# A change to a kernel

A Trainium2 kernel in raw Bass. Each change is traced through the code before it is run; then its result is given, and at the end why.

## The inputs

The reference program's inputs, by name, type and shape:

~~~text
dense_ctx: float32 [512, 16]
ids: int32 [512, 32]
tbl_0: float32 [1000, 128]
tbl_1: float32 [1250, 128]
tbl_2: float32 [1250, 128]
tbl_3: float32 [125000, 128]
tbl_4: float32 [12500, 128]
tbl_5: float32 [1000, 128]
tbl_6: float32 [12500, 128]
tbl_7: float32 [12500, 128]
tbl_8: float32 [12500, 128]
tbl_9: float32 [12500, 128]
tbl_10: float32 [1250, 128]
tbl_11: float32 [1000, 128]
tbl_12: float32 [1000, 128]
tbl_13: float32 [1000, 128]
tbl_14: float32 [1250, 128]
tbl_15: float32 [12500, 128]
tbl_16: float32 [1250, 128]
tbl_17: float32 [1250, 128]
tbl_18: float32 [1250, 128]
tbl_19: float32 [12500, 128]
tbl_20: float32 [12500, 128]
tbl_21: float32 [1000, 128]
tbl_22: float32 [1000, 128]
tbl_23: float32 [1000, 128]
tbl_24: float32 [1250, 128]
tbl_25: float32 [1250, 128]
tbl_26: float32 [1000, 128]
tbl_27: float32 [1000, 128]
tbl_28: float32 [1000, 128]
tbl_29: float32 [1250, 128]
tbl_30: float32 [1250, 128]
tbl_31: float32 [1250, 128]
W_top1: float32 [512, 512]
b_top1: float32 [512]
W_top2: float32 [512, 256]
b_top2: float32 [256]
W_top3: float32 [256, 1]
~~~

## The kernel

This version passes the check below.

~~~python
import concourse.bass as bass
from concourse import mybir
from contextlib import ExitStack
P = 128
B, F, D = 512, 32, 128
ROWS = [1000, 1250, 1250, 125000, 12500, 1000, 12500, 12500, 12500, 12500, 1250, 1000, 1000, 1000,
        1250, 12500, 1250, 1250, 1250, 12500, 12500, 1000, 1000, 1000, 1250, 1250, 1000, 1000,
        1000, 1250, 1250, 1250]
PICK = 14
PICKED = sorted(range(F), key=lambda f: (ROWS[f], f))[:PICK]
GATHERED = [f for f in range(F) if f not in PICKED]
SLOTS = GATHERED + PICKED
GF = len(GATHERED)
KR = [-(-ROWS[f] // P) for f in PICKED]
KRMAX = max(KR)
CHUNK0 = [sum(KR[:t]) for t in range(PICK + 1)]
STEPS = sorted(set(KR))
PIECE = 2
PIECES0 = KR[0] // PIECE
LOW_CUT, HOT_CUT = [4, 4, 2], [3]
def cut(k, sizes):
    at = [0]
    while at[-1] < k:
        at.append(min(k, at[-1] + sizes[min(len(at), len(sizes)) - 1]))
    return list(zip(at[:-1], at[1:]))
LOWS = [cut(KR[0], [PIECE])] + [cut(k, LOW_CUT) for k in KR[1:]]
LOW0 = [sum(len(p) for p in LOWS[:t]) for t in range(PICK + 1)]
BY_ACT = [2, 2, 2, 2, 2, 2, 2, 2, 2, 2, 2, 3, 3, 3]
TWOS = -(-PICK // 2)
ACT0 = [sum(BY_ACT[:t]) for t in range(PICK + 1)]
ACT_K0 = [KR[0] - BY_ACT[0]] + [0] * (PICK - 1)
DVE_K0 = [0] + BY_ACT[1:]
GRP, BLK = 64, 128
GROUPS, BLOCKS = B // GRP, B // BLK
TB, SUB = 4, 32
MORE = GF - 4 * TB
BANKS = 1 + BLK // SUB
NB = BLOCKS * BANKS
TILES = [TB if k % BANKS else MORE for k in range(NB)]
TILE0 = [sum(TILES[:k]) for k in range(NB + 1)]
TURNED = PICK - 1
TABLES_HELD, IDS_HELD, HOT, AWAY, ROWS_HELD = 3, 4, 16, 8, 4
CTX = 16
PAIR_K = 16
PC = F * PAIR_K // P
H1, H2 = 512, 256
N1, N2 = H1 // P, H2 // P
PARTS = [(0, 2), (2, 3), (3, 4)]
def build(nc, row_ids, pick_ids, tables, picked, context, w1, w2, small, y):
    f32, f32r, i32, i16 = mybir.dt.float32, mybir.dt.float32r, mybir.dt.int32, mybir.dt.int16
    ALU = mybir.AluOpType
    ACT = mybir.ActivationFunctionType
    ctx = ExitStack()
    with ctx:
        def sb(name, shape, dt):
            return ctx.enter_context(nc.sbuf_tensor(name, shape, dt))
        def pb(name):
            return ctx.enter_context(nc.psum_tensor(name, [P, B], f32))
        def sem(name):
            return ctx.enter_context(nc.semaphore(name))
        ident = sb("ident", [P, P], f32)
        id_sb = sb("id_sb", [P, 2, TILE0[NB]], i32)
        row_no = sb("row_no", [P, TILE0[NB]], i32)
        rows = sb("rows", [P, ROWS_HELD, TB, D], f32)
        emb = sb("emb", [P, B, F], f32)
        own_row_i = sb("own_row_i", [P, len(STEPS), KRMAX], i32)
        less_row = sb("less_row", [P, len(STEPS), KRMAX], f32)
        pick_id = sb("pick_id", [P, IDS_HELD, B], i16)
        home = sb("home", [P, 2, 2 * F, BLK // 4], f32)
        table = home[:, :, :, :].rearrange("p i c g -> p (i c g)")[:, 0:TABLES_HELD * KRMAX * D].rearrange(
            "p (t n) -> p t n", t=TABLES_HELD)
        high = sb("high", [P, TABLES_HELD, KRMAX * D], f32r)
        low = sb("low", [P, TABLES_HELD, KRMAX * D], f32r)
        onehot = sb("onehot", [P, HOT, B], f32r)
        away = sb("away", [P, AWAY, B], mybir.dt.float16)
        dot_sb = home
        pairs = sb("pairs", [P, BLOCKS, 4, PC, BLK // 4], f32)
        w1_sb = sb("w1_sb", [P, PC, H1], f32)
        w2_sb = sb("w2_sb", [P, N1, H2], f32)
        small_sb = sb("small_sb", [P, N1 + 2 * N2], f32)
        h1 = sb("h1", [P, N1, B], f32)
        h2 = sb("h2", [P, N2, B], f32)
        y_row = sb("y_row", [1, B], f32)
        b1 = small_sb[:, 0:N1]
        b2 = small_sb[:, N1:N1 + N2]
        w3 = small_sb[:, N1 + N2:N1 + 2 * N2]
        turn_ps = [pb(f"turn_ps{i}") for i in range(2)]
        free_ps = [pb(f"free_ps{i}") for i in range(2)]
        two_ps = [ctx.enter_context(nc.psum_tensor(f"two_ps{i}", [P, 2, B], f32)) for i in range(2)]
        pick_ps = [two_ps[(TWOS - 1) % 2][:, i, :] for i in range(2)]
        dot_ps = [free_ps, [two_ps[TWOS % 2][:, i, :] for i in range(2)]]
        own_ps = dot_ps[0][0][:, 0:len(STEPS) * KRMAX].rearrange("p (i k) -> p i k", k=KRMAX)
        h1_ps = [[pick_ps[r % 2][:, BLK * n:BLK * (n + 1)] for n in range(N1)] for r in range(BLOCKS - 1)]
        h1_ps += [[bank[:, 0:BLK] for bank in (turn_ps[0], turn_ps[1], dot_ps[0][1], dot_ps[1][0])]]
        h2_ps = [[dot_ps[0][0][:, 2 * BLK * n:2 * BLK * (n + 1)] for n in range(N2)],
                 [pick_ps[1][:, BLK * n:BLK * (n + 1)] for n in range(N2)],
                 [bank[:, 0:BLK] for bank in (dot_ps[1][1], dot_ps[0][0])]]
        y_ps = [pick_ps[0][0:1, 0:2 * BLK], pick_ps[0][0:1, 2 * BLK:3 * BLK], pick_ps[1][0:1, 0:BLK]]
        last_dot_ps = [dot_ps[1][1], dot_ps[0][1]]
        LAST = BLOCKS - 1
        dot_out = [nc.dram_tensor(f"dot_out{r}", (4, F * (F + 1), BLK // 4), f32).ap() for r in range(BLOCKS)]
        row_ids_in = sem("row_ids_in")
        pick_ids_in = [sem(f"pick_ids_in{t}") for t in range(PICK)]
        piece_in = [sem(f"piece_in{j}") for j in range(PIECES0)]
        table_in = [sem(f"table_in{t}") for t in range(PICK)]
        context_in = sem("context_in")
        weights_in = sem("weights_in")
        rows_in = [sem(f"rows_in{i}") for i in range(ROWS_HELD)]
        stored = sem("stored")
        ident_ready = sem("ident_ready")
        own_rows_made = sem("own_rows_made")
        own_row_ready = sem("own_row_ready")
        less_row_ready = sem("less_row_ready")
        row_no_ready = sem("row_no_ready")
        high_ready = sem("high_ready")
        low_ready = sem("low_ready")
        onehot_dve = sem("onehot_dve")
        away_ready = sem("away_ready")
        onehot_act = sem("onehot_act")
        picked_done = sem("picked_done")
        pick_emb_ready = sem("pick_emb_ready")
        turned = sem("turned")
        emb_ready = sem("emb_ready")
        last_emb_dve = sem("last_emb_dve")
        dots = sem("dots")
        dots_act = sem("dots_act")
        dots_dve = sem("dots_dve")
        dots_stored = [sem(f"dots_stored{r}") for r in range(BLOCKS)]
        pairs_in = [sem(f"pairs_in{r}") for r in range(BLOCKS)]
        h1_done = sem("h1_done")
        h1_act = sem("h1_act")
        h1_dve = sem("h1_dve")
        h2_done = sem("h2_done")
        h2_act = sem("h2_act")
        h2_dve = sem("h2_dve")
        y_done = sem("y_done")
        y_copied = sem("y_copied")
        def width(t):
            return KR[t] * D
        def by_dve(t):
            return CHUNK0[t] - ACT0[t]
        def samples(part):
            r0, r1 = PARTS[part]
            return slice(BLK * r0, BLK * r1)
        def copy_dots(copy, grp, j):
            at = GRP // 4 * (grp % 2) + GRP // 8 * j
            return copy(dot_sb[:, grp // 2 % 2, :, at:at + GRP // 8],
                        dot_ps[grp % 2][j][:, :].rearrange("p (g c) -> p c g", c=2 * F))
        def dots_store(queue, r, s):
            queue.dma_start(dot_out[r][s, 0:F * F, :].rearrange("(a j) g -> a j g", j=F),
                            dot_sb[32 * s:32 * s + 32, r % 2, F * (s % 2):F * (s % 2) + F, :]
                            ).then_inc(dots_stored[r], 16)
        def pairs_load(queue, r, q):
            skewed = dot_out[r].rearrange("s (a x) g -> a s x g", x=F + 1)
            queue.dma_start(pairs[32 * q:32 * q + 32, r, :, :, :].rearrange("a s c g -> a s (c g)"),
                            skewed[:, :, 1 + PC * q:1 + PC * (q + 1), :].rearrange("a s c g -> a s (c g)")
                            ).then_inc(pairs_in[r], 16)
        def copy_last_emb(copy, half):
            out = emb[:, B - SUB:B, 8 * half:8 * half + 8].rearrange("p b (i f) -> p i b f", i=TB // 2)
            return copy(out, turn_ps[(NB - 1 + half) % 2][:, 0:2 * P].rearrange("p (i b f) -> p i b f", i=TB // 2, f=4))
        def copy_last_dots(copy, half):
            at = BLK // 4 - GRP // 8 + GRP // 16 * half
            return copy(dot_sb[:, LAST % 2, :, at:at + GRP // 16],
                        last_dot_ps[half][:, 0:B // 2].rearrange("p (g c) -> p c g", c=2 * F))
        block = ctx.enter_context(nc.Block())
        @block.sync
        def _(sp):
            def ids_load(t):
                if t >= IDS_HELD:
                    sp.wait_ge(onehot_dve, by_dve(t - IDS_HELD + 1))
                    sp.wait_ge(away_ready, ACT0[t - IDS_HELD + 1])
                sp.dma_start(pick_id[:, t % IDS_HELD, :], pick_ids[:, t, :]).then_inc(pick_ids_in[t], 16)
            def table_load(t):
                if t >= TABLES_HELD:
                    sp.wait_ge(low_ready, LOW0[t - TABLES_HELD + 1])
                sp.dma_start(table[:, t % TABLES_HELD, 0:width(t)],
                             picked[P * CHUNK0[t]:P * CHUNK0[t + 1], :].rearrange("(p k) d -> p (k d)", k=KR[t])
                             ).then_inc(table_in[t], 16)
            sp.dma_start(id_sb[:, :, :], row_ids).then_inc(row_ids_in, 16)
            first = picked[0:P * KR[0], :].rearrange("(p k) d -> p (k d)", k=KR[0])
            n = PIECE * D
            for j in range(PIECES0):
                sp.dma_start(table[:, 0, n * j:n * (j + 1)], first[:, n * j:n * (j + 1)]).then_inc(piece_in[j], 16)
            table_load(1)
            for t in range(2, PICK):
                ids_load(t)
                table_load(t)
            for r in range(BLOCKS):
                sp.dma_start(dot_out[r][:, F * F:F * F + CTX, :], context[r]).then_inc(context_in, 16)
            sp.dma_start(small_sb[:, :], small).then_inc(weights_in, 16)
            for c in (0, 2):
                sp.dma_start(w1_sb[:, c:c + 2, :], w1[:, c:c + 2, :]).then_inc(weights_in, 16)
            sp.dma_start(w2_sb[:, :, :], w2.rearrange("(c p) n -> p c n", p=P)).then_inc(weights_in, 16)
            sp.wait_ge(context_in, 16 * BLOCKS)
            def block_out(r):
                sp.wait_ge(dots_act, 2 * r + 2 + (r == LAST))
                sp.wait_ge(dots_dve, 2 * r + 2)
                for s in mine(r):
                    dots_store(sp, r, s)
            def block_in(r):
                sp.wait_ge(dots_stored[r], 64)
                for q in mine(r):
                    pairs_load(sp, r, q)
            def mine(r):
                return range(4 if r == 2 else 2)
            block_out(0)
            block_in(0)
            block_out(1)
            block_in(1)
            block_out(2)
            block_in(2)
            block_out(LAST)
            block_in(LAST)
            sp.wait_ge(y_copied, 2)
            sp.dma_start(y.rearrange("b o -> o b"), y_row[:, :]).then_inc(stored, 16)
            sp.wait_ge(stored, 16)
        @block.gpsimd
        def _(pool):
            for i, k in enumerate(STEPS):
                pool.iota(own_row_i[:, i, 0:k], [[1, k]], base=0, channel_multiplier=k).then_inc(own_rows_made, 1)
            pool.memset(ident[:, :], 0.0).then_inc(ident_ready, 1)
            pool.wait_ge(ident_ready, 1)
            pool.affine_select(out=ident[:, :], in_=ident[:, :], compare_op=ALU.not_equal, fill=1.0,
                               base=0, pattern=[[-1, P]], channel_multiplier=1).then_inc(ident_ready, 1)
            pool.wait_ge(row_no_ready, 1)
            for k in range(NB):
                if k >= ROWS_HELD:
                    pool.wait_ge(turned, k - ROWS_HELD + 1)
                for i in range(TILES[k]):
                    c = TILE0[k] + i
                    pool.indirect_dma_start(
                        rows[:, k % ROWS_HELD, i, :], None, tables,
                        bass.IndirectOffsetOnAxis(ap=row_no[:, c:c + 1], axis=0)
                    ).then_inc(rows_in[k % ROWS_HELD], 16)
        @block.vector
        def _(dve):
            def split_low(t, a, b):
                at = t % TABLES_HELD
                dve.tensor_tensor(low[:, at, a:b], table[:, at, a:b], high[:, at, a:b],
                                  ALU.subtract).then_inc(low_ready, 1)
            def make_onehots(t, k0, k1):
                i, k = STEPS.index(KR[t]), k0
                while k < k1:
                    c = CHUNK0[t] + k
                    n = min(k1 - k, HOT - c % HOT)
                    if c + n > HOT:
                        dve.wait_ge(picked_done, c + n - HOT)
                    ids = pick_id[:, t % IDS_HELD, :].unsqueeze(1).broadcast_to([P, n, B])
                    own = own_ps[:, i, k:k + n].unsqueeze(2).broadcast_to([P, n, B])
                    dve.tensor_tensor(onehot[:, c % HOT:c % HOT + n, :], ids, own, ALU.is_equal).then_inc(onehot_dve, n)
                    k += n
            def relu(out, sums, bias, n):
                return dve.tensor_scalar(out, sums, bias[:, n:n + 1], 0.0, ALU.add, ALU.max)
            def dots_out(grp):
                dve.wait_ge(dots, 2 * grp + 2)
                if grp >= 4:
                    dve.wait_ge(dots_stored[grp // 2 - 2], 64)
                copy_dots(dve.tensor_copy, grp, 1).then_inc(dots_dve, 1)
            dve.wait_ge(own_rows_made, len(STEPS))
            for i, k in enumerate(STEPS):
                dve.tensor_copy(own_ps[:, i, 0:k], own_row_i[:, i, 0:k]).then_inc(own_row_ready, 1)
            dve.wait_ge(row_ids_in, 16)
            dve.tensor_tensor(row_no[:, :], id_sb[:, 0, :], id_sb[:, 1, :].bitcast(f32), ALU.add).then_inc(row_no_ready, 1)
            dve.wait_ge(own_row_ready, len(STEPS))
            for i, k in enumerate(STEPS):
                dve.tensor_scalar(less_row[:, i, 0:k], own_ps[:, i, 0:k], -1.0, None, ALU.mult).then_inc(less_row_ready, 1)
            dve.wait_ge(pick_ids_in[0], 16)
            for j in range(PIECES0):
                make_onehots(0, PIECE * j, min(PIECE * (j + 1), KR[0] - BY_ACT[0]))
                dve.wait_ge(high_ready, j + 1)
                split_low(0, PIECE * D * j, PIECE * D * (j + 1))
            for t in range(1, PICK):
                dve.wait_ge(high_ready, PIECES0 + t)
                if t >= TABLES_HELD:
                    dve.wait_ge(picked_done, CHUNK0[t - TABLES_HELD + 1])
                dve.wait_ge(pick_ids_in[t], 16)
                hots = cut(KR[t] - BY_ACT[t], HOT_CUT)
                for i in range(max(len(hots), len(LOWS[t]))):
                    if i < len(LOWS[t]):
                        split_low(t, D * LOWS[t][i][0], D * LOWS[t][i][1])
                    if i < len(hots):
                        make_onehots(t, DVE_K0[t] + hots[i][0], DVE_K0[t] + hots[i][1])
            def relu1(r):
                dve.wait_ge(h1_done, r + 1)
                for n in range(N1):
                    last = relu(h1[:, n, BLK * r:BLK * (r + 1)], h1_ps[r][n], b1, n)
                last.then_inc(h1_dve, 1)
            for grp in range(GROUPS - 2):
                dots_out(grp)
            relu1(0)
            relu1(1)
            dots_out(GROUPS - 2)
            dve.wait_ge(turned, NB)
            copy_last_emb(dve.tensor_copy, 1).then_inc(last_emb_dve, 1)
            dve.wait_ge(dots, 2 * GROUPS)
            copy_last_dots(dve.tensor_copy, 0).then_inc(dots_dve, 1)
            relu1(2)
            for part in (0, 1):
                dve.wait_ge(h2_done, part + 1)
                for n in range(N2):
                    last = relu(h2[:, n, samples(part)], h2_ps[part][n], b2, n)
                last.then_inc(h2_dve, 1)
            for n in (1, 3):
                dve.wait_ge(h1_done, BLOCKS + n)
                relu(h1[:, n, samples(2)], h1_ps[LAST][n], b1, n).then_inc(h1_dve, 1)
            dve.wait_ge(h2_done, 4)
            relu(h2[:, 1, samples(2)], h2_ps[2][1], b2, 1).then_inc(h2_dve, 1)
        @block.scalar
        def _(act):
            def copy(out, in_):
                return act.activation(out, in_, ACT.Copy)
            def relu(out, sums, bias, n):
                return act.activation(out, sums, ACT.Relu, bias=bias[:, n:n + 1])
            def split_high(t):
                act.wait_ge(table_in[t], 16)
                if t >= TABLES_HELD:
                    act.wait_ge(picked_done, CHUNK0[t - TABLES_HELD + 1])
                at = t % TABLES_HELD
                copy(high[:, at, 0:width(t)], table[:, at, 0:width(t)]).then_inc(high_ready, 1)
            def make_away(t):
                i = STEPS.index(KR[t])
                act.wait_ge(pick_ids_in[t], 16)
                for n in range(BY_ACT[t]):
                    m, k = ACT0[t] + n, ACT_K0[t] + n
                    if m >= AWAY:
                        act.wait_ge(onehot_act, m - AWAY + 1)
                    act.activation(away[:, m % AWAY, :], pick_id[:, t % IDS_HELD, :], ACT.Abs,
                                   bias=less_row[:, i, k:k + 1]).then_inc(away_ready, 1)
            def make_onehots(t):
                for m in range(ACT0[t], ACT0[t + 1]):
                    c = CHUNK0[t] + ACT_K0[t] - ACT0[t] + m
                    act.wait_ge(away_ready, m + 1)
                    if c >= HOT:
                        act.wait_ge(picked_done, c - HOT + 1)
                    act.activation(onehot[:, c % HOT, :], away[:, m % AWAY, :], ACT.Relu, bias=1.0, scale=-1.0
                                   ).then_inc(onehot_act, 1)
            def pick_out(two):
                t0, t1 = 2 * two, min(2 * two + 2, PICK)
                act.wait_ge(picked_done, CHUNK0[t1])
                copy(emb[:, :, GF + t0:GF + t1],
                     two_ps[two % 2][:, 0:t1 - t0, :].rearrange("p t b -> p b t")).then_inc(pick_emb_ready, 1)
            def emb_out(k):
                act.wait_ge(turned, k + 1)
                r, u = divmod(k, BANKS)
                if u == 0:
                    out = emb[:, BLK * r:BLK * (r + 1), 4 * TB:GF]
                    in_ = turn_ps[k % 2][:, 0:MORE * P].rearrange("p (f b) -> p b f", f=MORE)
                else:
                    b0 = BLK * r + SUB * (u - 1)
                    out = emb[:, b0:b0 + SUB, 0:4 * TB].rearrange("p b (i f) -> p i b f", i=TB)
                    in_ = turn_ps[k % 2][:, :].rearrange("p (i b f) -> p i b f", i=TB, f=4)
                copy(out, in_).then_inc(emb_ready, 1)
            def dots_out(grp):
                act.wait_ge(dots, 2 * grp + 1)
                if grp >= 4:
                    act.wait_ge(dots_stored[grp // 2 - 2], 64)
                copy_dots(copy, grp, 0).then_inc(dots_act, 1)
            for t in range(2):
                act.dma_start(pick_id[:, t, :], pick_ids[:, t, :]).then_inc(pick_ids_in[t], 16)
            for j in range(PIECES0):
                act.wait_ge(piece_in[j], 16)
                n = PIECE * D
                copy(high[:, 0, n * j:n * (j + 1)], table[:, 0, n * j:n * (j + 1)]).then_inc(high_ready, 1)
            act.wait_ge(less_row_ready, len(STEPS))
            make_away(0)
            make_onehots(0)
            make_away(1)
            split_high(1)
            make_onehots(1)
            make_away(2)
            split_high(2)
            for t in range(PICK):
                if t + 2 < PICK:
                    make_onehots(t + 2)
                if t % 2 or t == PICK - 1:
                    pick_out(t // 2)
                if t:
                    emb_out(t - 1)
                if t + 3 < PICK:
                    make_away(t + 3)
                    split_high(t + 3)
            def half_out(r):
                act.wait_ge(dots_act, 2 * r + 2)
                act.wait_ge(dots_dve, 2 * r + 2)
                for s in (2, 3):
                    dots_store(act, r, s)
            def half_in(r):
                act.wait_ge(dots_stored[r], 64)
                for q in (2, 3):
                    pairs_load(act, r, q)
            dots_out(0)
            dots_out(1)
            half_out(0)
            emb_out(TURNED)
            dots_out(2)
            dots_out(3)
            half_in(0)
            for k in range(TURNED + 1, NB - 5):
                emb_out(k)
            half_out(1)
            dots_out(4)
            dots_out(5)
            emb_out(NB - 5)
            emb_out(NB - 4)
            half_in(1)
            dots_out(6)
            emb_out(NB - 3)
            emb_out(NB - 2)
            dots_out(7)
            act.wait_ge(turned, NB)
            copy_last_emb(copy, 0).then_inc(emb_ready, 1)
            act.wait_ge(dots, 2 * GROUPS)
            copy_last_dots(copy, 1).then_inc(dots_act, 1)
            act.wait_ge(dots_dve, GROUPS)
            act.wait_ge(dots_act, GROUPS + 1)
            for s in (2, 3):
                dots_store(act, LAST, s)
            act.wait_ge(dots_stored[LAST], 64)
            for q in (2, 3):
                pairs_load(act, LAST, q)
            for n in (0, 2):
                act.wait_ge(h1_done, BLOCKS + n)
                relu(h1[:, n, samples(2)], h1_ps[LAST][n], b1, n).then_inc(h1_act, 1)
            act.wait_ge(y_done, 1)
            copy(y_row[:, 0:3 * BLK].rearrange("p (r g s) -> p r s g", r=3, s=4),
                 pick_ps[0][0:1, 0:3 * BLK].rearrange("p (r s g) -> p r s g", r=3, s=4)).then_inc(y_copied, 1)
            act.wait_ge(h2_done, 3)
            relu(h2[:, 0, samples(2)], h2_ps[2][0], b2, 0).then_inc(h2_act, 1)
            act.wait_ge(y_done, 2)
            copy(y_row[:, 3 * BLK:B].rearrange("p (g s) -> p s g", s=4),
                 y_ps[2].rearrange("p (s g) -> p s g", s=4)).then_inc(y_copied, 1)
        @block.tensor
        def _(pe):
            def pick(t):
                if t >= 4:
                    pe.wait_ge(pick_emb_ready, t // 2 - 1)
                at, out = t % TABLES_HELD, two_ps[t // 2 % 2][:, t % 2, :]
                for k in range(KR[t]):
                    c = CHUNK0[t] + k
                    for i, (first, _) in enumerate(LOWS[t]):
                        if k == first:
                            pe.wait_ge(low_ready, LOW0[t] + i + 1)
                    if 0 <= k - ACT_K0[t] < BY_ACT[t]:
                        pe.wait_ge(onehot_act, ACT0[t] + k - ACT_K0[t] + 1)
                    else:
                        pe.wait_ge(onehot_dve, by_dve(t) + k - DVE_K0[t] + 1)
                    pe.matmul(out, high[:, at, D * k:D * (k + 1)], onehot[:, c % HOT, :],
                              start=(k == 0), stop=False)
                    pe.matmul(out, low[:, at, D * k:D * (k + 1)], onehot[:, c % HOT, :],
                              start=False, stop=(k == KR[t] - 1)).then_inc(picked_done, 1)
            def turn(k):
                pe.wait_ge(rows_in[k % ROWS_HELD], 16 * sum(TILES[k % ROWS_HELD:k + 1:ROWS_HELD]))
                if k >= 2:
                    pe.wait_ge(emb_ready, k - 1)
                if k == NB - 1:
                    pe.wait_ge(emb_ready, k)
                for i in range(TILES[k]):
                    bank, at = k % 2, i
                    if k == NB - 1:
                        bank, at = (k + i // 2) % 2, i % 2
                    last = pe.transpose(turn_ps[bank][:, at * P:(at + 1) * P], rows[:, k % ROWS_HELD, i, :], ident[:, :])
                last.then_inc(turned, 1)
            def dot(grp, j):
                r, half = divmod(2 * grp + j, BANKS - 1)
                pe.wait_ge(emb_ready, BANKS * r + half + 2)
                if grp >= 2:
                    if j == 0:
                        pe.wait_ge(dots_act, grp - 1)
                    else:
                        pe.wait_ge(dots_dve, grp - 1)
                final = grp == GROUPS - 1 and j == 1
                if final:
                    pe.wait_ge(last_emb_dve, 1)
                    pe.wait_ge(dots_dve, grp)
                for i in range(GRP // 4):
                    g, h = divmod(i, 2)
                    b = GRP * grp + GRP // 2 * j + 2 * i
                    e = emb[:, b:b + 2, :].rearrange("p b f -> p (b f)")
                    bank = dot_ps[grp % 2][j]
                    if final:
                        bank, g = last_dot_ps[g // 4], g % 4
                    out = bank[64 * h:64 * h + 64, 64 * g:64 * g + 64]
                    last = pe.matmul(out, e, e, start=True, stop=True, tile_position=(0, 64 * h))
                last.then_inc(dots, 1)
            def dot_group(grp):
                dot(grp, 0)
                dot(grp, 1)
            def sum1(r, n):
                for c in range(PC):
                    last = pe.matmul(h1_ps[r][n], w1_sb[:, c, n * P:(n + 1) * P], pairs[:, r:r + 1, :, c, :],
                                     start=(c == 0), stop=(c == PC - 1))
                return last
            def layer1(r):
                pe.wait_ge(pairs_in[r], 64)
                for n in range(N1):
                    last = sum1(r, n)
                last.then_inc(h1_done, 1)
            def sum2(part, n, c):
                return pe.matmul(h2_ps[part][n], w2_sb[:, c, n * P:(n + 1) * P], h1[:, c, samples(part)],
                                 start=(c == 0), stop=(c == N1 - 1))
            def sum3(part):
                for c in range(N2):
                    last = pe.matmul(y_ps[part], w3[:, c:c + 1], h2[:, c, samples(part)],
                                     start=(c == 0), stop=(c == N2 - 1))
                return last
            pe.wait_ge(ident_ready, 2)
            for t in range(PICK):
                pick(t)
                if t:
                    turn(t - 1)
            pe.wait_ge(pick_emb_ready, TWOS)
            dot_group(0)
            dot_group(1)
            turn(TURNED)
            dot_group(2)
            dot_group(3)
            for k in range(TURNED + 1, NB - 5):
                turn(k)
            dot_group(4)
            dot_group(5)
            turn(NB - 5)
            turn(NB - 4)
            dot(6, 0)
            pe.wait_ge(weights_in, 64)
            layer1(0)
            layer1(1)
            turn(NB - 3)
            turn(NB - 2)
            dot(6, 1)
            dot(7, 0)
            pe.wait_ge(pairs_in[2], 64)
            pe.wait_ge(h1_dve, 1)
            sum1(2, 0)
            turn(NB - 1)
            sum1(2, 1)
            dot(7, 1)
            sum1(2, 2)
            sum1(2, 3).then_inc(h1_done, 1)
            pe.wait_ge(h1_dve, 2)
            pe.wait_ge(dots_act, GROUPS - 1)
            for n in range(N2):
                for c in range(N1):
                    last = sum2(0, n, c)
            last.then_inc(h2_done, 1)
            pe.wait_ge(h1_dve, 3)
            for n in range(N2):
                for c in range(N1):
                    last = sum2(1, n, c)
            last.then_inc(h2_done, 1)
            pe.wait_ge(pairs_in[LAST], 64)
            pe.wait_ge(emb_ready, NB)
            pe.wait_ge(dots_dve, GROUPS)
            pe.wait_ge(dots_act, GROUPS + 1)
            for n in range(N1):
                sum1(LAST, n).then_inc(h1_done, 1)
            pe.wait_ge(h2_dve, 2)
            sum3(0)
            sum3(1).then_inc(y_done, 1)
            for c in range(N1):
                if c % 2:
                    pe.wait_ge(h1_dve, BLOCKS + c // 2)
                else:
                    pe.wait_ge(h1_act, 1 + c // 2)
                for n in range(N2):
                    last = sum2(2, n, c)
                    if c == N1 - 1:
                        last.then_inc(h2_done, 1)
            pe.wait_ge(h2_act, 1)
            pe.wait_ge(h2_dve, 3)
            sum3(2).then_inc(y_done, 1)
def layout(inputs):
    import numpy as np
    ids = np.asarray(inputs["ids"])
    tbl = [np.asarray(inputs[f"tbl_{f}"]) for f in range(F)]
    start = np.cumsum([0] + [ROWS[f] for f in GATHERED])[:GF].astype(np.float32)
    def by_gather(a):
        tiles = []
        for r in range(BLOCKS):
            of = a[BLK * r:BLK * (r + 1)]
            tiles += [of[:, f] for f in range(4 * TB, GF)]
            tiles += [of[SUB * u:SUB * (u + 1), 4 * i:4 * i + 4].reshape(P) for u in range(BLK // SUB) for i in range(TB)]
        return np.stack(tiles, axis=1)
    starts = by_gather(np.broadcast_to(start, (B, GF)))
    row_ids = np.stack([by_gather(ids[:, GATHERED]), starts.view(ids.dtype)], axis=1)
    order = np.arange(B).reshape(BLOCKS, BLK // 4, 4).transpose(0, 2, 1).reshape(B)
    context = np.asarray(inputs["dense_ctx"])[order].T.reshape(CTX, BLOCKS, 4, BLK // 4).transpose(1, 2, 0, 3)
    w_top1 = np.asarray(inputs["W_top1"])
    place = np.zeros((F, F), np.int64)
    iu, ju = np.triu_indices(F, k=1)
    place[iu, ju] = place[ju, iu] = np.arange(len(iu))
    w1 = np.zeros((F, PAIR_K, H1), w_top1.dtype)
    for a in range(F - 1):
        for k in range(PAIR_K):
            i, j = divmod((F + 1) * a + k + 1, F)
            w1[a, k] = w_top1[place[SLOTS[i], SLOTS[j]]]
    w1[F - 1] = w_top1[len(iu):]
    small = np.concatenate([np.asarray(inputs["b_top1"]).reshape(N1, P).T,
                            np.asarray(inputs["b_top2"]).reshape(N2, P).T,
                            np.asarray(inputs["W_top3"]).reshape(N2, P).T], axis=1)
    return {
        "row_ids": np.ascontiguousarray(row_ids),
        "pick_ids": np.ascontiguousarray(np.broadcast_to(
            np.ascontiguousarray(ids[:, PICKED].T).view(np.int16)[:, ::2], (P, PICK, B))),
        "tables": np.concatenate([tbl[f] for f in GATHERED]),
        "picked": np.concatenate([np.pad(tbl[f], ((0, P * k - ROWS[f]), (0, 0))) for f, k in zip(PICKED, KR)]),
        "context": np.ascontiguousarray(context),
        "w1": np.ascontiguousarray(w1.reshape(F, 4, PC, H1).transpose(1, 0, 2, 3).reshape(P, PC, H1)),
        "w2": np.asarray(inputs["W_top2"]),
        "small": np.ascontiguousarray(small),
    }
def kernel(**inputs):
    import concourse.bacc as bacc
    from concourse.bass_utils import run_bass_kernel_spmd
    nc = bacc.Bacc("TRN2", target_bir_lowering=False, num_devices=1)
    arrays = layout(inputs)
    aps = [nc.dram_tensor(n, a.shape, mybir.dt.from_np(a.dtype), kind="ExternalInput").ap()
           for n, a in arrays.items()]
    y = nc.dram_tensor("y", (B, 1), mybir.dt.float32, kind="ExternalOutput").ap()
    build(nc, *aps, y)
    return run_bass_kernel_spmd(nc, [arrays], core_ids=[0]).results[0]["y"]
~~~

## The check

Each version is built for the chip and then run in the instruction-level simulator with its race detector on. The run must end, and the outputs must be finite and agree with the reference within bounds. A version can fail by a data race, a semaphore race, a deadlock, NaN or inf, wrong values, a read of memory that it has not written, or a refusal by the build. The simulator fills memory that was never written with NaN and refuses most reads of bytes that still belong to an earlier tile.

## Change 1, to the kernel above

~~~diff
--- before.py
+++ after.py
@@ -45,7 +45,8 @@
 PC = F * PAIR_K // P
 H1, H2 = 512, 256
 N1, N2 = H1 // P, H2 // P
-PARTS = [(0, 2), (2, 3), (3, 4)]
+PARTS = [(0, 256), (256, 384), (384, 448), (448, 512)]
+HALF = BLK // 8
 def build(nc, row_ids, pick_ids, tables, picked, context, w1, w2, small, y):
     f32, f32r, i32, i16 = mybir.dt.float32, mybir.dt.float32r, mybir.dt.int32, mybir.dt.int16
     ALU = mybir.AluOpType
@@ -74,7 +75,8 @@
         onehot = sb("onehot", [P, HOT, B], f32r)
         away = sb("away", [P, AWAY, B], mybir.dt.float16)
         dot_sb = home
-        pairs = sb("pairs", [P, BLOCKS, 4, PC, BLK // 4], f32)
+        pairs = sb("pairs", [P, BLOCKS - 1, 4, PC, BLK // 4], f32)
+        late_pairs = sb("late_pairs", [P, 2, 4, PC, HALF], f32)
         w1_sb = sb("w1_sb", [P, PC, H1], f32)
         w2_sb = sb("w2_sb", [P, N1, H2], f32)
         small_sb = sb("small_sb", [P, N1 + 2 * N2], f32)
@@ -92,13 +94,18 @@
         own_ps = dot_ps[0][0][:, 0:len(STEPS) * KRMAX].rearrange("p (i k) -> p i k", k=KRMAX)
         h1_ps = [[pick_ps[r % 2][:, BLK * n:BLK * (n + 1)] for n in range(N1)] for r in range(BLOCKS - 1)]
         h1_ps += [[bank[:, 0:BLK] for bank in (turn_ps[0], turn_ps[1], dot_ps[0][1], dot_ps[1][0])]]
+        h1_ps = h1_ps[:BLOCKS - 1] + [[turn_ps[0][:, GRP * n:GRP * (n + 1)] for n in range(N1)],
+                                      [bank[:, 0:GRP] for bank in h1_ps[BLOCKS - 1]]]
         h2_ps = [[dot_ps[0][0][:, 2 * BLK * n:2 * BLK * (n + 1)] for n in range(N2)],
                  [pick_ps[1][:, BLK * n:BLK * (n + 1)] for n in range(N2)],
-                 [bank[:, 0:BLK] for bank in (dot_ps[1][1], dot_ps[0][0])]]
-        y_ps = [pick_ps[0][0:1, 0:2 * BLK], pick_ps[0][0:1, 2 * BLK:3 * BLK], pick_ps[1][0:1, 0:BLK]]
+                 [dot_ps[1][1][:, GRP * n:GRP * (n + 1)] for n in range(N2)],
+                 [bank[:, 0:GRP] for bank in (dot_ps[1][1], dot_ps[0][0])]]
+        y_ps = [pick_ps[0][0:1, 0:2 * BLK], pick_ps[0][0:1, 2 * BLK:3 * BLK],
+                pick_ps[1][0:1, 0:GRP], pick_ps[1][0:1, GRP:2 * GRP]]
         last_dot_ps = [dot_ps[1][1], dot_ps[0][1]]
         LAST = BLOCKS - 1
-        dot_out = [nc.dram_tensor(f"dot_out{r}", (4, F * (F + 1), BLK // 4), f32).ap() for r in range(BLOCKS)]
+        dot_out = [nc.dram_tensor(f"dot_out{r}", (4, F * (F + 1), BLK // 4), f32).ap() for r in range(LAST)]
+        dot_out += [nc.dram_tensor(f"late_out{u}", (4, F * (F + 1), HALF), f32).ap() for u in range(2)]
         row_ids_in = sem("row_ids_in")
         pick_ids_in = [sem(f"pick_ids_in{t}") for t in range(PICK)]
         piece_in = [sem(f"piece_in{j}") for j in range(PIECES0)]
@@ -125,8 +132,8 @@
         dots = sem("dots")
         dots_act = sem("dots_act")
         dots_dve = sem("dots_dve")
-        dots_stored = [sem(f"dots_stored{r}") for r in range(BLOCKS)]
-        pairs_in = [sem(f"pairs_in{r}") for r in range(BLOCKS)]
+        dots_stored = [sem(f"dots_stored{r}") for r in range(BLOCKS + 1)]
+        pairs_in = [sem(f"pairs_in{r}") for r in range(BLOCKS + 1)]
         h1_done = sem("h1_done")
         h1_act = sem("h1_act")
         h1_dve = sem("h1_dve")
@@ -140,19 +147,20 @@
         def by_dve(t):
             return CHUNK0[t] - ACT0[t]
         def samples(part):
-            r0, r1 = PARTS[part]
-            return slice(BLK * r0, BLK * r1)
+            return slice(*PARTS[part])
         def copy_dots(copy, grp, j):
             at = GRP // 4 * (grp % 2) + GRP // 8 * j
             return copy(dot_sb[:, grp // 2 % 2, :, at:at + GRP // 8],
                         dot_ps[grp % 2][j][:, :].rearrange("p (g c) -> p c g", c=2 * F))
         def dots_store(queue, r, s):
-            queue.dma_start(dot_out[r][s, 0:F * F, :].rearrange("(a j) g -> a j g", j=F),
-                            dot_sb[32 * s:32 * s + 32, r % 2, F * (s % 2):F * (s % 2) + F, :]
-                            ).then_inc(dots_stored[r], 16)
+            own = dot_sb[32 * s:32 * s + 32, min(r, LAST) % 2, F * (s % 2):F * (s % 2) + F, :]
+            if r >= LAST:
+                own = own[:, :, HALF * (r - LAST):HALF * (r - LAST + 1)]
+            queue.dma_start(dot_out[r][s, 0:F * F, :].rearrange("(a j) g -> a j g", j=F), own).then_inc(dots_stored[r], 16)
         def pairs_load(queue, r, q):
             skewed = dot_out[r].rearrange("s (a x) g -> a s x g", x=F + 1)
-            queue.dma_start(pairs[32 * q:32 * q + 32, r, :, :, :].rearrange("a s c g -> a s (c g)"),
+            to = pairs[32 * q:32 * q + 32, r, :, :, :] if r < LAST else late_pairs[32 * q:32 * q + 32, r - LAST, :, :, :]
+            queue.dma_start(to.rearrange("a s c g -> a s (c g)"),
                             skewed[:, :, 1 + PC * q:1 + PC * (q + 1), :].rearrange("a s c g -> a s (c g)")
                             ).then_inc(pairs_in[r], 16)
         def copy_last_emb(copy, half):
@@ -185,16 +193,26 @@
             for t in range(2, PICK):
                 ids_load(t)
                 table_load(t)
-            for r in range(BLOCKS):
+            for r in range(LAST):
                 sp.dma_start(dot_out[r][:, F * F:F * F + CTX, :], context[r]).then_inc(context_in, 16)
+            for u in range(2):
+                sp.dma_start(dot_out[LAST + u][:, F * F:F * F + CTX, :],
+                             context[LAST][:, :, HALF * u:HALF * (u + 1)]).then_inc(context_in, 16)
             sp.dma_start(small_sb[:, :], small).then_inc(weights_in, 16)
             for c in (0, 2):
                 sp.dma_start(w1_sb[:, c:c + 2, :], w1[:, c:c + 2, :]).then_inc(weights_in, 16)
             sp.dma_start(w2_sb[:, :, :], w2.rearrange("(c p) n -> p c n", p=P)).then_inc(weights_in, 16)
-            sp.wait_ge(context_in, 16 * BLOCKS)
+            sp.wait_ge(context_in, 16 * (BLOCKS + 1))
             def block_out(r):
-                sp.wait_ge(dots_act, 2 * r + 2 + (r == LAST))
-                sp.wait_ge(dots_dve, 2 * r + 2)
+                if r < LAST:
+                    sp.wait_ge(dots_act, 2 * r + 2)
+                    sp.wait_ge(dots_dve, 2 * r + 2)
+                elif r == LAST:
+                    sp.wait_ge(dots_act, GROUPS - 1)
+                    sp.wait_ge(dots_dve, GROUPS - 1)
+                else:
+                    sp.wait_ge(dots_act, GROUPS + 1)
+                    sp.wait_ge(dots_dve, GROUPS)
                 for s in mine(r):
                     dots_store(sp, r, s)
             def block_in(r):
@@ -202,7 +220,7 @@
                 for q in mine(r):
                     pairs_load(sp, r, q)
             def mine(r):
-                return range(4 if r == 2 else 2)
+                return range(4 if r in (2, LAST) else 2)
             block_out(0)
             block_in(0)
             block_out(1)
@@ -210,7 +228,9 @@
             block_out(2)
             block_in(2)
             block_out(LAST)
+            block_out(LAST + 1)
             block_in(LAST)
+            block_in(LAST + 1)
             sp.wait_ge(y_copied, 2)
             sp.dma_start(y.rearrange("b o -> o b"), y_row[:, :]).then_inc(stored, 16)
             sp.wait_ge(stored, 16)
@@ -283,7 +303,7 @@
             def relu1(r):
                 dve.wait_ge(h1_done, r + 1)
                 for n in range(N1):
-                    last = relu(h1[:, n, BLK * r:BLK * (r + 1)], h1_ps[r][n], b1, n)
+                    last = relu(h1[:, n, samples(2) if r == LAST else slice(BLK * r, BLK * (r + 1))], h1_ps[r][n], b1, n)
                 last.then_inc(h1_dve, 1)
             for grp in range(GROUPS - 2):
                 dots_out(grp)
@@ -295,16 +315,18 @@
             dve.wait_ge(dots, 2 * GROUPS)
             copy_last_dots(dve.tensor_copy, 0).then_inc(dots_dve, 1)
             relu1(2)
-            for part in (0, 1):
+            for part in range(3):
+                if part == 1:
+                    relu1(LAST)
                 dve.wait_ge(h2_done, part + 1)
                 for n in range(N2):
                     last = relu(h2[:, n, samples(part)], h2_ps[part][n], b2, n)
                 last.then_inc(h2_dve, 1)
             for n in (1, 3):
-                dve.wait_ge(h1_done, BLOCKS + n)
-                relu(h1[:, n, samples(2)], h1_ps[LAST][n], b1, n).then_inc(h1_dve, 1)
-            dve.wait_ge(h2_done, 4)
-            relu(h2[:, 1, samples(2)], h2_ps[2][1], b2, 1).then_inc(h2_dve, 1)
+                dve.wait_ge(h1_done, BLOCKS + 1 + n)
+                relu(h1[:, n, samples(3)], h1_ps[LAST + 1][n], b1, n).then_inc(h1_dve, 1)
+            dve.wait_ge(h2_done, 5)
+            relu(h2[:, 1, samples(3)], h2_ps[3][1], b2, 1).then_inc(h2_dve, 1)
         @block.scalar
         def _(act):
             def copy(out, in_):
@@ -414,21 +436,21 @@
             act.wait_ge(dots_dve, GROUPS)
             act.wait_ge(dots_act, GROUPS + 1)
             for s in (2, 3):
-                dots_store(act, LAST, s)
-            act.wait_ge(dots_stored[LAST], 64)
+                dots_store(act, LAST + 1, s)
+            act.wait_ge(dots_stored[LAST + 1], 64)
             for q in (2, 3):
-                pairs_load(act, LAST, q)
+                pairs_load(act, LAST + 1, q)
             for n in (0, 2):
-                act.wait_ge(h1_done, BLOCKS + n)
-                relu(h1[:, n, samples(2)], h1_ps[LAST][n], b1, n).then_inc(h1_act, 1)
+                act.wait_ge(h1_done, BLOCKS + 1 + n)
+                relu(h1[:, n, samples(3)], h1_ps[LAST + 1][n], b1, n).then_inc(h1_act, 1)
             act.wait_ge(y_done, 1)
             copy(y_row[:, 0:3 * BLK].rearrange("p (r g s) -> p r s g", r=3, s=4),
                  pick_ps[0][0:1, 0:3 * BLK].rearrange("p (r s g) -> p r s g", r=3, s=4)).then_inc(y_copied, 1)
-            act.wait_ge(h2_done, 3)
-            relu(h2[:, 0, samples(2)], h2_ps[2][0], b2, 0).then_inc(h2_act, 1)
+            act.wait_ge(h2_done, 4)
+            relu(h2[:, 0, samples(3)], h2_ps[3][0], b2, 0).then_inc(h2_act, 1)
             act.wait_ge(y_done, 2)
-            copy(y_row[:, 3 * BLK:B].rearrange("p (g s) -> p s g", s=4),
-                 y_ps[2].rearrange("p (s g) -> p s g", s=4)).then_inc(y_copied, 1)
+            copy(y_row[:, 3 * BLK:B].rearrange("p (u g s) -> p u s g", u=2, s=4),
+                 pick_ps[1][0:1, 0:2 * GRP].rearrange("p (u s g) -> p u s g", u=2, s=4)).then_inc(y_copied, 1)
         @block.tensor
         def _(pe):
             def pick(t):
@@ -487,7 +509,8 @@
                 dot(grp, 1)
             def sum1(r, n):
                 for c in range(PC):
-                    last = pe.matmul(h1_ps[r][n], w1_sb[:, c, n * P:(n + 1) * P], pairs[:, r:r + 1, :, c, :],
+                    own = pairs[:, r:r + 1, :, c, :] if r < LAST else late_pairs[:, r - LAST:r - LAST + 1, :, c, :]
+                    last = pe.matmul(h1_ps[r][n], w1_sb[:, c, n * P:(n + 1) * P], own,
                                      start=(c == 0), stop=(c == PC - 1))
                 return last
             def layer1(r):
@@ -542,32 +565,40 @@
                 for c in range(N1):
                     last = sum2(0, n, c)
             last.then_inc(h2_done, 1)
+            pe.wait_ge(emb_ready, NB)
+            layer1(LAST)
             pe.wait_ge(h1_dve, 3)
             for n in range(N2):
                 for c in range(N1):
                     last = sum2(1, n, c)
             last.then_inc(h2_done, 1)
-            pe.wait_ge(pairs_in[LAST], 64)
-            pe.wait_ge(emb_ready, NB)
-            pe.wait_ge(dots_dve, GROUPS)
+            pe.wait_ge(h1_dve, 4)
             pe.wait_ge(dots_act, GROUPS + 1)
-            for n in range(N1):
-                sum1(LAST, n).then_inc(h1_done, 1)
+            for n in range(N2):
+                for c in range(N1):
+                    last = sum2(2, n, c)
+            last.then_inc(h2_done, 1)
             pe.wait_ge(h2_dve, 2)
             sum3(0)
             sum3(1).then_inc(y_done, 1)
+            pe.wait_ge(pairs_in[LAST + 1], 64)
+            pe.wait_ge(dots_dve, GROUPS)
+            for n in range(N1):
+                sum1(LAST + 1, n).then_inc(h1_done, 1)
+            pe.wait_ge(h2_dve, 3)
+            sum3(2)
             for c in range(N1):
                 if c % 2:
-                    pe.wait_ge(h1_dve, BLOCKS + c // 2)
+                    pe.wait_ge(h1_dve, BLOCKS + 1 + c // 2)
                 else:
                     pe.wait_ge(h1_act, 1 + c // 2)
                 for n in range(N2):
-                    last = sum2(2, n, c)
+                    last = sum2(3, n, c)
                     if c == N1 - 1:
                         last.then_inc(h2_done, 1)
             pe.wait_ge(h2_act, 1)
-            pe.wait_ge(h2_dve, 3)
-            sum3(2).then_inc(y_done, 1)
+            pe.wait_ge(h2_dve, 4)
+            sum3(3).then_inc(y_done, 1)
 def layout(inputs):
     import numpy as np
     ids = np.asarray(inputs["ids"])
~~~

### Trace

1. The diff, in order.
 - `PARTS` becomes sample ranges (0,256), (256,384), (384,448), (448,512). `HALF` = 16.
 - `pairs` loses block 3. `late_pairs` [P,2,4,4,16] is new.
 - `h1_ps[3]` is four 64-column slices of `turn_ps[0]`. `h1_ps[4]` is 64 columns each of `turn_ps[0]`, `turn_ps[1]`, `dot_ps[0][1]`, `dot_ps[1][0]`.
 - `h2_ps[2]` is two slices of `dot_ps[1][1]`. `h2_ps[3]` is `dot_ps[1][1]` and `dot_ps[0][0]`. `y_ps` gains a fourth piece in `pick_ps[1]`.
 - DRAM `late_out0/1` replace `dot_out3`. `dots_stored` and `pairs_in` have five entries.
 - `dots_store`, `pairs_load`, the context loads, and SP's `block_out`, `mine` and call list change.
 - The DVE, ACT and PE tails are renumbered and reordered.

2. Space and names. `pairs` shrinks by 4·4·32·4 = 2048 bytes per partition; `late_pairs` adds 2·4·4·16·4 = 2048. The net is zero. Two semaphores are added to fewer than a hundred. In the `h1_ps` reassignment the right side still sees the old list, so `h1_ps[BLOCKS - 1]` gives the four [P,128] slices, cut to 64.

3. Does the early store read only finished dots? `copy_dots` for group 6 writes columns 0..7 (ACT) and 8..15 (DVE) of `dot_sb[:, 1]`. `block_out(3)` waits `dots_act` >= 7 and `dots_dve` >= 7, which are `dots_out(6)` on each engine. The store takes `own[:, :, 0:16]`. Group 7 writes 16..23 (ACT), 24..27 (DVE) and 28..31 (ACT), all outside the store's bytes. `block_out(4)` waits 9 and 8, all of group 7, and reads 16..31. For r = 4, `min(r, LAST) % 2` = 1, the right half.

4. DMA counts. Context: 3 + 2 loads, 80 = `16 * (BLOCKS + 1)`. `dots_stored[3]`: four SP stores, 64. `dots_stored[4]`: `mine(4)` gives two on SP, ACT adds s = 2, 3, so 64. `pairs_in[3]`: four SP loads. `pairs_in[4]`: two plus two. ACT's loads read context rows of `late_out1`; ACT never waits `context_in`, but `dots_stored[4]` >= 64 includes SP stores issued after SP's `context_in` wait. That closes it.

5. Layout of the late tensors. `skewed` reads rows 33a+1..33a+16; for a = 31 these are 1024..1039, the 16 context rows. The destination (c g) is 4·16 contiguous. A matmul reads `late_pairs[:, u:u+1, :, c, :]`, 64 columns in (s g) order, output 64 wide. ACT's last copy reads `(u s g)` with g = 16 and writes y_row[384 + 64u + 4g + s]. Group 6 holds samples 384..447 with g = 0..15, so the order agrees.

6. Semaphore numbers in the tail.
 - `h1_done`: layer1(0) 1, layer1(1) 2, sum1(2,3) 3, layer1(3) 4, then 5..8. DVE waits 6 and 8 for n = 1, 3; ACT waits 5 and 7.
 - `h1_dve`: 1, 2, 3, then `relu1(LAST)` 4, then 5 and 6. PE waits 5 for c = 1 and 6 for c = 3.
 - `h2_done`: 1, 2, 3, then 4 for n = 0 and 5 for n = 1. ACT waits 4, DVE waits 5.
 - `h2_dve`: 1, 2, 3, 4. PE waits 2, 3, 4 in turn. `y_done` is 1, then 2.

7. layer1(3) writes `turn_ps[0]`. With NB = 20, `turn(19)` puts tiles 2, 3 in bank 0, read by DVE's `copy_last_emb(…, 1)`. PE passed `last_emb_dve` >= 1 in `dot(7, 1)` earlier, and `emb_ready` >= 20 covers ACT's read of bank 1. Four groups share the bank but run one after another, so a later start clears bits only after the previous sum is complete, and the data stays. The Trainium skill's PSUM page says `first_mm` clears bits, not data.

8. sum2(2) writes `dot_ps[1][1]`, whose last reader is DVE's `copy_last_dots(…, 0)`. Has the removal of `pe.wait_ge(dots_dve, GROUPS)` before this point opened a race? PE waits `h1_dve` >= 4, signalled by `relu1(LAST)`, after that copy on the DVE queue. The Trainium skill's PSUM page calls the VectorE queue strict FIFO, and its vector page has the next operation start only after the pipe empties; the later completion therefore covers the PSUM read. No race follows.

9. sum1(4, n) banks. `turn_ps[0]`: `relu1(LAST)` read it, closed by `h1_dve` >= 4. `turn_ps[1]`: `emb_ready` 20. `dot_ps[0][1]`: ACT's final copy, `dots_act` >= 9. `dot_ps[1][0]`: `dots_out(7)`, `dots_act` 8. DVE may still read `dot_ps[1][1]` for h2 part 2 meanwhile, a different bank.

10. sum2(3) banks. `dot_ps[1][1]` was read by DVE for part 2; `pe.wait_ge(h2_dve, 3)` stands before. `dot_ps[0][0]` was read for part 0, covered by `h2_dve` >= 2. ACT reads n = 0 after `h2_done` 4 while PE writes only the other bank.

11. Output banks. sum3(0), sum3(1) write `pick_ps[0]`, last read by `relu1(2)`, covered by `h1_dve` 3. sum3(2) writes `pick_ps[1]`, read by DVE for h2 part 1, covered by `h2_dve` 2. ACT's first y copy may run beside it, but in `pick_ps[0]`. sum3(3) writes columns 64..127 and leaves 0..63. ACT reads them after `y_done` 2.

12. Can the new order lock? SP issues `block_out(4)` before `block_in(3)`, so pairs 3 depend on `dot(7, 1)`. PE reaches that dot needing pairs only through block 2. DVE copies its last dots before `relu1(2)`, then needs sum2(0), which PE issues before layer1(3). `relu1(LAST)` needs `h1_done` 4, issued by PE before it waits `h1_dve` 4; between them PE waits only `h1_dve` 3, already given. ACT needs `h1_done` 7 before its y copies, and PE's `sum1` sums do not wait on those copies. No cycle appears.

13. h1 and h2 slices: part 2 writes 384..447, part 3 writes 448..511, disjoint from PE's reads of the other part. All h2 columns are written before sum3 reads them.

14. Weighing: every count, bank and layout closes. The riskiest access is sum2(2) into `dot_ps[1][1]` without a direct `dots_dve` wait, closed by `pe.wait_ge(h1_dve, 4)`. The next is the early half-block store, closed by the `GROUPS - 1` waits. The version is expected to pass.

Verdict before the run: it passes the check (chance of passing: 90 in 100).

### Result

The version passed the check. It also gave the right result on a Trainium2 chip.

## Why change 1 passed

A near version failed with a data race:

~~~text
PsumBankConflict: PSUM bank conflict (core 0): DVE READ(two_ps0) and the earlier PE WRITE(two_ps0) both use PSUM bank 5, partitions 0-31, and nothing orders them: the earlier instruction is PE instruction #644 and engine DVE is only synchronized with PE instructions through #636.
Prior Instruction I-1815 :  PE Matmult out=[dt.float32@two_ps0_set+640:[[1024, 128], [1, 128]]] in=[dt.float32@h1_set+1792:[[2048, 128], [1, 128]], dt.float32@w2_sb_set+896:[[1024, 128], [1, 128]]] start_tensor_calc=False stop_tensor_calc=True tile_size=(128, 128) tile_position=(0, 0)  update:S[h2_done]++1
[cut]
~~~

From that version to this one:

~~~diff
--- before.py
+++ after.py
@@ -95,9 +95,9 @@
         h1_ps = [[pick_ps[r % 2][:, BLK * n:BLK * (n + 1)] for n in range(N1)] for r in range(BLOCKS - 1)]
         h1_ps += [[bank[:, 0:BLK] for bank in (turn_ps[0], turn_ps[1], dot_ps[0][1], dot_ps[1][0])]]
-        h1_ps = h1_ps[:BLOCKS - 1] + [[pick_ps[1][:, 2 * BLK + GRP * n:2 * BLK + GRP * (n + 1)] for n in range(N1)],
+        h1_ps = h1_ps[:BLOCKS - 1] + [[turn_ps[0][:, GRP * n:GRP * (n + 1)] for n in range(N1)],
                                       [bank[:, 0:GRP] for bank in h1_ps[BLOCKS - 1]]]
         h2_ps = [[dot_ps[0][0][:, 2 * BLK * n:2 * BLK * (n + 1)] for n in range(N2)],
                  [pick_ps[1][:, BLK * n:BLK * (n + 1)] for n in range(N2)],
-                 [dot_ps[1][0][:, 2 * BLK + GRP * n:2 * BLK + GRP * (n + 1)] for n in range(N2)],
+                 [dot_ps[1][1][:, GRP * n:GRP * (n + 1)] for n in range(N2)],
                  [bank[:, 0:GRP] for bank in (dot_ps[1][1], dot_ps[0][0])]]
         y_ps = [pick_ps[0][0:1, 0:2 * BLK], pick_ps[0][0:1, 2 * BLK:3 * BLK],
@@ -566,6 +566,7 @@
                     last = sum2(0, n, c)
             last.then_inc(h2_done, 1)
+            pe.wait_ge(emb_ready, NB)
+            layer1(LAST)
             pe.wait_ge(h1_dve, 3)
-            layer1(LAST)
             for n in range(N2):
                 for c in range(N1):
@@ -582,5 +583,4 @@
             sum3(1).then_inc(y_done, 1)
             pe.wait_ge(pairs_in[LAST + 1], 64)
-            pe.wait_ge(emb_ready, NB)
             pe.wait_ge(dots_dve, GROUPS)
             for n in range(N1):
~~~

The risky moment is DVE's `relu1(LAST)`. It starts at `h1_done` 4, when the PE goes straight on to the part 1 sums, which write `h2_ps[1]` in `pick_ps[1]`. The PE waits only for `h1_dve` 3 there; `h1_dve` 4, which marks the end of that read, is awaited after those sums. No semaphore separates the two, so the banks must differ. `[turn_ps[0][:, GRP * n:GRP * (n + 1)] for n in range(N1)]` makes them differ.

The near version put these sums at `pick_ps[1][:, 2 * BLK + GRP * n:...]`, columns 256 to 511 of the bank whose columns 0 to 255 hold `h2_ps[1]`. The reported write fits `sum2(1, 1, 3)`: `two_ps0_set+640` is `pick_ps[1]` column 128, `h1_set+1792` is 3·512 + 256, and it increments `h2_done`. DVE was synchronized through PE #636, and the write is #644, eight matmuls on, which matches N2·N1 = 8. The reader is likely `relu1(LAST)`; the printed part does not name its instruction.

The rule is in the message and on the Trainium skill's PSUM page: a TensorE write and a VectorE read in one bank and quadrant collide, even at disjoint columns. `h2_ps[2]` likewise left `dot_ps[1][0]`, which `sum1(LAST + 1, 3)` writes while DVE may read part 2; that clash was not run.

The trace in hindsight. The forecast was right. Steps 8 to 11 decided it by walking the banks, but none pairs `relu1(LAST)` reading `turn_ps[0]` with the part 1 `sum2` writing `pick_ps[1]`, the place where the near version broke. Step 14 names `sum2(2)` into `dot_ps[1][1]` as the riskiest access; `pe.wait_ge(h1_dve, 4)` does close that one. Step 8 is false where it has "the next operation start only after the pipe empties": the skill's vector page adds that a next operation which is not held starts earlier, so the strict FIFO queue is the firmer support. The recomputed counts hold: context 80, `h1_done` 8, `h2_done` 5, `h2_dve` 4. The passing run settles the doubts about races and a lock for the simulator.

To carry over. When a change splits a block's tail so that an activation on DVE overlaps further matmuls, list every PE write between the producer's increment and the wait for that read, and check that none shares a PSUM bank and quadrant with the read, whatever the columns.
